# A change to a kernel

A Trainium2 kernel in raw Bass. Each change is traced through the code before it is run; then its result is given, and at the end why.

## The kernel

This version passes the check below. Parts that the changes do not touch are left out, as marked.

~~~python
from contextlib import ExitStack
import concourse.bass as bass
from concourse import mybir
F32 = mybir.dt.float32
F16 = mybir.dt.float16
BF16 = mybir.dt.bfloat16
I32 = mybir.dt.int32
ACT = mybir.ActivationFunctionType
ALU = mybir.AluOpType
AX = mybir.AxisListType
ds = bass.ds
P = 128
D = 256
KB = D // P
HW = 64
S = HW * HW
NT = S // P
GT = 4
# ... lines 19 to 41 left out
def semaphore(nc, name):
    IN_USE.append(nc.alloc_semaphore(name))
    return IN_USE[-1]
def clear_semaphores(nc):
    nc.clear_and_free_semaphores(IN_USE)
    IN_USE.clear()
    nc.all_engine_barrier()
def make_identities(nc, ident32, ident16):
    ident_zero = semaphore(nc, "ident_zero")
    ident_done = semaphore(nc, "ident_done")
    with nc.Block() as block:
        @block.gpsimd
        def _(pool):
            pool.memset(ident32[:, :], 0.0).then_inc(ident_zero, 1)
            pool.memset(ident16[:, :], 0.0).then_inc(ident_zero, 1)
            pool.wait_ge(ident_zero, 2)
            for m in (ident32, ident16):
                pool.affine_select(out=m[:, :], in_=m[:, :], compare_op=ALU.not_equal, fill=1.0,
                                   base=0, pattern=[[-1, P]], channel_multiplier=1).then_inc(ident_done, 1)
            pool.wait_ge(ident_done, 2)
def load_and_split_tokens(nc, x_dram, w_dram, temp_dram, ident32, xc, xp, xh, xl, rstd, tau, wh, wl):
    MO = 3 * D // P
    ctx = ExitStack()
    with ctx:
        sb = lambda name, shape, dt: ctx.enter_context(nc.sbuf_tensor(name, shape, dt))
        ps = lambda name, shape: ctx.enter_context(nc.psum_tensor(name, shape, F32))
        sem = lambda name: semaphore(nc, name)
        XQ = 4
        QC = S // XQ
        wn = sb("wn", [P, MO, D], F32)
        wt = sb("wt", [P, KB, 3 * D], F32)
        wmean = sb("wmean", [P, MO], F32)
        xstats = sb("xstats", [P, NT, 6], F32)
        mv = sb("mv", [P, NT, 2], F32)
        sd = sb("sd", [P, NT], F32)
        eps = sb("eps", [P, 1], F32)
        ptx = [ps(f"ptx{i}", [P, 2, D]) for i in range(3)]
        ptw = [ps(f"ptw{i}", [P, 4, P]) for i in range(2)]
        w_in = sem("w_in")
        t_in = sem("t_in")
        x_in = [sem(f"x_in{i}") for i in range(XQ)]
        w_step = sem("w_step")
        w_cent = sem("w_cent")
        wt_ready = sem("wt_ready")
        wt_used = sem("wt_used")
        wh_ready = sem("wh_ready")
        xp_ready = sem("xp_ready")
        xh_ready = sem("xh_ready")
        xt_ready = sem("xt_ready")
        xt_used = sem("xt_used")
        agg = sem("agg")
# ... lines 93 to 99 stand in the diff
            for q in range(XQ):
                sp.dma_start(xc[:, :, q * QC:(q + 1) * QC],
                             x_dram.rearrange("b (k p) h w -> p (b k) (h w)", p=P)[:, :, q * QC:(q + 1) * QC]
                             ).then_inc(x_in[q], 16)
            sp.dma_start(tau[:, :], temp_dram.rearrange("h a b -> (h a b)").partition_broadcast(P)).then_inc(t_in, 16)
            sp.wait_ge(t_in, 16)
        @block.vector
        def _(dve):
            dve.memset(eps[:, :], LN_C_EPS).then_inc(eps_ready, 1)
            dve.wait_ge(w_in, 16)
            dve.tensor_reduce(wmean[:, :], wn[:, :, :], AX.X, ALU.add).then_inc(w_step, 1)
            dve.wait_ge(w_step, 1)
            dve.tensor_scalar(wmean[:, :], wmean[:, :], -1.0 / D, None, ALU.mult).then_inc(w_step, 1)
            dve.wait_ge(w_step, 2)
            for m in range(MO):
                dve.tensor_scalar(wn[:, m, :], wn[:, m, :], wmean[:, m:m + 1], None, ALU.add).then_inc(w_cent, 1)
            for k in range(KB):
                for i, (m0, m1) in enumerate(((0, 4), (4, MO))):
                    n = 2 * k + i
                    dve.wait_ge(wt_ready, n + 1)
                    dve.tensor_scalar(wt[:, k, m0 * P:m1 * P], ptw[n % 2][:, 0:m1 - m0, :].rearrange("p a b -> p (a b)"),
                                      W_SCALE, None, ALU.mult).then_inc(wt_used, 1)
# ... lines 122 to 130 stand in the diff
                        last = dve.bn_stats(xstats[:, 2 * n + j, :], ptx[n % 3][:, j, :])
                    last.then_inc(xt_used, 1)
            dve.wait_ge(xt_used, NT // 2)
            for t in range(NT):
                last = dve.bn_aggr(mv[:, t, :], xstats[:, t, :])
# ... lines 136 to 142 stand in the diff
            act.activation(wh[:, :, :], wt[:, :, :], ACT.Copy).then_inc(wh_ready, 1)
            for q in range(XQ):
                act.wait_ge(x_in[q], 16)
                for k in range(KB):
                    c = slice(q * QC, (q + 1) * QC)
                    act.activation(xp[:, k, c].rearrange("p (b r i) -> p b r i", b=QC // CHUNK, r=ROWS_PER),
                                   xc[:, k, c].rearrange("p (b i r) -> p b r i", b=QC // CHUNK, r=ROWS_PER),
                                   ACT.Copy).then_inc(xp_ready, 1)
                act.wait_ge(xp_ready, KB * (q + 1))
                act.activation(xh[:, :, c], xp[:, :, c], ACT.Copy).then_inc(xh_ready, 1)
            act.wait_ge(agg, 1)
            act.wait_ge(eps_ready, 1)
            act.activation(sd[:, :], mv[:, :, 1], ACT.Sqrt, bias=eps[:, 0:1]).then_inc(sd_ready, 1)
        @block.tensor
        def _(pe):
            pe.wait_ge(w_cent, MO)
            for k in range(KB):
                for i, (m0, m1) in enumerate(((0, 4), (4, MO))):
                    n = 2 * k + i
                    if n >= 2:
                        pe.wait_ge(wt_used, n - 1)
                    for m in range(m0, m1):
                        last = pe.transpose(ptw[n % 2][:, m - m0, :], wn[:, m, k * P:(k + 1) * P], ident32[:, :])
                    last.then_inc(wt_ready, 1)
            for n in range(NT // 2):
                pe.wait_ge(xp_ready, KB * (n * XQ * 2 // NT + 1))
                if n >= 3:
                    pe.wait_ge(xt_used, n - 2)
                for j in range(2):
                    for k in range(KB):
                        last = pe.transpose(ptx[n % 3][:, j, k * P:(k + 1) * P],
                                            xp[:, k, (2 * n + j) * P:(2 * n + j + 1) * P], ident32[:, :])
                last.then_inc(xt_ready, 1)
def project_qkv(nc, xh, xl, rstd, tau, wh, wl, scratch, qk, vs):
    assert QK_SCALE == W_SCALE
    ctx = ExitStack()
    with ctx:
        sb = lambda name, shape, dt: ctx.enter_context(nc.sbuf_tensor(name, shape, dt))
        ps = lambda name, shape: ctx.enter_context(nc.psum_tensor(name, shape, F32))
        sem = lambda name: semaphore(nc, name)
        QK = 2 * D
        NH2 = 2 * HEADS
        qs, ks = qk[:, :, :, 0:2 * DH], qk[:, :, :, 2 * DH:4 * DH]
        part = lambda n: scratch[:, n // 2, n % 2 * GT * QK:(n % 2 + 1) * GT * QK].rearrange("p (t c) -> p t c", t=GT)
        raw = [part(u) for u in range(2)]
        vraw = [sb(f"vraw{u}", [P, GT, D], F32) for u in range(2)]
        sq = [part(2 + u) for u in range(2)]
        ss = sb("ss", [P, GT, NH2], F32)
        nrm = sb("nrm", [P, GT, NH2], F32)
        inv = sb("inv", [P, GT, NH2], F32)
# ... lines 193 to 205 left out
        block = ctx.enter_context(nc.Block())
        @block.tensor
        def _(pe):
            with pe.Fori(0, NT // 2) as it:
                for u in range(2):
                    tile = it * 2 + u
                    pe.wait_ge(qkv_taken, tile + 1)
                    first, last_of = {}, {}
                    n = 0
                    for k in range(KB):
                        for xx, ww in ((xh, wh), (xl, wh), (xh, wl)):
                            lhs = xx[:, k, ds(tile * P, P)]
                            pe.matmul(pqk[u][:, :], lhs, ww[:, k, 0:QK], start=(n == 0), stop=(n == 5))
                            last = pe.matmul(pv[u][:, 0:D], lhs, ww[:, k, QK:QK + D], start=(n == 0), stop=(n == 5))
                            n += 1
                    last.then_inc(qkv_ready, 1)
# ... lines 222 to 284 left out
        def _(pool):
            pool.wait_ge(ones_set, 1)
            with pool.Fori(0, NG // 2) as it:
                for u in range(2):
                    g = it * 2 + u
                    for t in range(GT):
# ... lines 291 to 294 left out
                        for dst, src, hi, lo in ((qs, rv[:, 0], 0, DH), (ks, rv[:, 1], DH, 0), (vs, vv, 0, DH)):
                            row = dst[:, ds(g * GT + t, 1), :, :].squeeze(1)
                            last = pool.tensor_tensor(row[:, :, lo:lo + DH], src, row[:, :, hi:hi + DH], ALU.subtract)
                    last.then_inc(raw_free[u], 2)
def attention(nc, qk, vs, tau, ident16, aout, sorted_dram):
    ctx = ExitStack()
    with ctx:
        sb = lambda name, shape, dt: ctx.enter_context(nc.sbuf_tensor(name, shape, dt))
        ps = lambda name, shape, dt=F32: ctx.enter_context(nc.psum_tensor(name, shape, dt))
        sem = lambda name: semaphore(nc, name)
# ... lines 305 to 348 left out
        block = ctx.enter_context(nc.Block())
# ... lines 350 to 352 left out
        def pairs_of_chunks(eng, step):
            with eng.Fori(0, HEADS * NCH // 2 - 1) as it:
# ... lines 355 to 359 left out
        def _(pool):
            def low(c, g):
                pool.wait_ge(prob_ready, c * NGRP + g + 1)
                p, l = prob[g % PBUF], plow[g % PBUF]
                pool.tensor_tensor(l[:, DVE_COLS:GC], p[:, DVE_COLS:GC], high(p)[:, DVE_COLS:GC],
                                   ALU.subtract).then_inc(lowp_ready, 1)
# ... lines 366 to 450 left out
        def _(dve):
# ... lines 452 to 466 left out
            def low(c, g):
                dve.wait_ge(prob_ready, c * NGRP + g + 1)
                p, l = prob[g % PBUF], plow[g % PBUF]
                dve.tensor_tensor(l[:, 0:DVE_COLS], p[:, 0:DVE_COLS], high(p)[:, 0:DVE_COLS],
                                  ALU.subtract).then_inc(low_ready, 1)
# ... lines 472 to 503 left out
        def _(pe):
# ... lines 505 to 516 left out
            def times_v(c, g, u):
                pe.wait_ge(low_ready, c * NGRP + g + 1)
                pe.wait_ge(lowp_ready, c * NGRP + g + 1)
                for i in range(GROUP):
                    v = vs[:, g * GROUP + i, ds(c // NCH, 1), 0:VN].squeeze(1)
                    for j in range(SPT):
                        cols = slice(i * CHUNK + j * P, i * CHUNK + (j + 1) * P)
# ... lines 524 to 555 left out
E_N = 8
TOP = 2
ET = 256
EH = ET // P
MAXT = (TOP * S + E_N * (ET - 1)) // ET
ROWS = MAXT * ET
BIG = 1e30
def turn_and_split_weights(nc, name, weights, ident32):
    N = len(weights)
    ctx = ExitStack()
    with ctx:
# ... lines 567 to 570 left out
        w_in = [semaphore(nc, name + f"w_in{i}") for i in range(N)]
        turned = semaphore(nc, name + "turned")
        scaled = semaphore(nc, name + "scaled")
        high_ready = semaphore(nc, name + "high_ready")
        low_ready = semaphore(nc, name + "low_ready")
        block = ctx.enter_context(nc.Block())
        @block.sync
        def _(sp):
            for i, (w_dram, _, _, _, _) in enumerate(weights):
                sp.dma_start(wn[i][:, :, :], w_dram.rearrange("(m p) c -> p m c", p=P)).then_inc(w_in[i], 16)
        @block.tensor
        def _(pe):
            for i, (_, rows, cols, _, _) in enumerate(weights):
                pe.wait_ge(w_in[i], 16)
                for k in range(cols // P):
                    for m in range(rows // P):
                        last = pe.transpose(pt[i][:, k * rows + m * P:k * rows + (m + 1) * P],
                                            wn[i][:, m, k * P:(k + 1) * P], ident32[:, :])
                last.then_inc(turned, 1)
        @block.vector
        def _(dve):
            for i, (_, rows, cols, _, _) in enumerate(weights):
                dve.wait_ge(turned, i + 1)
                dve.tensor_scalar(wt[i][:, :, :], pt[i][:, 0:rows * cols // P].rearrange("p (k r) -> p k r", r=rows),
                                  W_SCALE, None, ALU.mult).then_inc(scaled, 1)
            for i, (_, _, _, high, _) in enumerate(weights):
                dve.wait_ge(scaled, i + 1)
                dve.tensor_copy(high, wt[i][:, :, :]).then_inc(high_ready, 1)
            for i, (_, _, _, high, low) in enumerate(weights):
                dve.wait_ge(high_ready, i + 1)
                dve.tensor_tensor(low, wt[i][:, :, :], high, ALU.subtract).then_inc(low_ready, 1)
            dve.wait_ge(low_ready, N)
def project_attention(nc, x_dram, w_dram, aout, ident32, tok, stats):
    ctx = ExitStack()
    with ctx:
        sb = lambda name, shape, dt: ctx.enter_context(nc.sbuf_tensor(name, shape, dt))
        ps = lambda name, shape: ctx.enter_context(nc.psum_tensor(name, shape, F32))
        sem = lambda name: semaphore(nc, name)
# ... lines 609 to 624 left out
        block = ctx.enter_context(nc.Block())
# ... lines 626 to 628 left out
        def _(sp):
            src = x_dram.rearrange("b (k p) h w -> p (b k) (h w)", p=P)
            with sp.Fori(0, NG // 2) as it:
                for u in range(2):
                    sp.wait_ge(x_used, it * 2 + u + 1)
                    sp.dma_start(xg[u][:, :, :], src[:, :, ds((it * 2 + u) * GT * P, GT * P)]).then_inc(x_in[u], 16)
        @block.scalar
        def _(act):
            for q in range(AQ):
                act.activation(ah[:, :, q * AC:(q + 1) * AC], aout[:, :, q * AC:(q + 1) * AC], ACT.Copy).then_inc(ah_ready, 1)
            with act.Fori(0, NG // 2) as it:
                for u in range(2 * GT):
                    tile = it * (2 * GT) + u
                    act.wait_ge(pe_ready, tile + 1)
                    act.sem_inc(x_going, 1)
                    act.activation(tok[:, ds(tile, 1), :].squeeze(1), px[u % 2][:, 0:D], ACT.Copy).then_inc(x_taken, 1)
        @block.vector
        def _(dve):
            for q in range(AQ):
                dve.wait_ge(ah_ready, q + 1)
                dve.tensor_tensor(al[:, :, q * AC:(q + 1) * AC], aout[:, :, q * AC:(q + 1) * AC],
                                  ah[:, :, q * AC:(q + 1) * AC], ALU.subtract).then_inc(al_ready, 1)
# ... lines 651 to 682 left out
def token_norm(nc, name, stats, eps_value, mean, rstd):
    ctx = ExitStack()
    with ctx:
# ... lines 686 to 689 left out
        aggregated = semaphore(nc, name + "aggregated")
        rooted = semaphore(nc, name + "rooted")
        out = semaphore(nc, name + "out")
        block = ctx.enter_context(nc.Block())
        @block.vector
        def _(dve):
            dve.memset(eps[:, :], eps_value)
            for t in range(NT):
                last = dve.bn_aggr(mv[:, t, :], stats[:, t, :])
            last.then_inc(aggregated, 1)
            dve.wait_ge(aggregated, 1)
            dve.tensor_copy(mean[:, :], mv[:, :, 0]).then_inc(out, 1)
            dve.wait_ge(rooted, 1)
            dve.reciprocal(rstd[:, :], sd[:, :]).then_inc(out, 1)
            dve.wait_ge(out, 2)
        @block.scalar
        def _(act):
            act.wait_ge(aggregated, 1)
            act.activation(sd[:, :], mv[:, :, 1], ACT.Sqrt, bias=eps[:, 0:1]).then_inc(rooted, 1)
def logits_and_rows(nc, name, tok, mean, rstd, gate_dram, gate_by_expert, ident32, logits, rows16, add_norm):
    NX = 4
    ctx = ExitStack()
    with ctx:
        sb = lambda n, shape, dt: ctx.enter_context(nc.sbuf_tensor(name + n, shape, dt))
        ps = lambda n, shape: ctx.enter_context(nc.psum_tensor(name + n, shape, F32))
        sem = lambda n: semaphore(nc, name + n)
        gate = sb("gate", [P, KB, E_N], F32)
# ... lines 717 to 728 left out
        block = ctx.enter_context(nc.Block())
        @block.sync
        def _(sp):
            with nc.allow_non_contiguous_dma(reason="the gate's few weights"):
                src = gate_dram.rearrange("e (k p) -> p k e", p=P) if gate_by_expert else \
                    gate_dram.rearrange("(k p) e -> p k e", p=P)
                for k in range(KB):
                    sp.dma_start(gate[:, k, :], src[:, k, :]).then_inc(gate_in, 16)
            sp.wait_ge(gate_in, 16 * KB)
        @block.vector
        def _(dve):
            def norm(t, u):
# ... lines 741 to 743 left out
                dve.tensor_scalar(xn[u][:, :], x, mean[:, ds(t, 1)], rstd[:, ds(t, 1)],
                                  ALU.subtract, ALU.mult).then_inc(xn_ready, 1)
# ... lines 746 to 748 left out
                dve.tensor_copy(rows16[:, ds(t, 1), 0:D].squeeze(1), xn[u][:, :]).then_inc(hi_ready, 1)
            def take(t, u):
                dve.wait_ge(multiplied, t + 3)
                dve.tensor_copy(logits[:, ds(t, 1), :].squeeze(1), pl[u % 2][:, 0:E_N]).then_inc(taken, 1)
# ... lines 753 to 763 left out
        def _(pe):
# ... lines 765 to 770 left out
            def mult(t, u):
                pe.wait_ge(xt_ready, t + 3)
                pe.wait_ge(taken, t + 1)
                for k in range(KB):
                    last = pe.matmul(pl[u % 2][:, 0:E_N], xt[u % 2][:, k * P:(k + 1) * P], gate[:, k, :],
# ... lines 776 to 790 left out
        def _(act):
            act.sem_inc(xt_ready, 2)
            with act.Fori(0, NT // 2) as it:
                for u in range(2):
                    t = it * 2 + u
                    act.wait_ge(turned, t + 1 + NX)
                    act.wait_ge(multiplied, t + 1)
                    act.activation(xt[u][:, :], pt[u][:, 0:D], ACT.Copy).then_inc(xt_ready, 1)
        @block.gpsimd
        def _(pool):
            pool.sem_inc(lo_ready, NX)
            with pool.Fori(0, NT // NX) as it:
                for u in range(NX):
                    t = it * NX + u
                    row = rows16[:, ds(t, 1), :].squeeze(1)
                    pool.wait_ge(hi_ready, t + 1)
                    pool.tensor_tensor(row[:, D:2 * D], xn[u][:, :], row[:, 0:D], ALU.subtract).then_inc(lo_ready, 1)
def make_routing_constants(nc, below, ones, steps, first, tile_no):
    made = semaphore(nc, "rc_set")
    with nc.Block() as block:
        @block.gpsimd
        def _(pool):
            pool.memset(ones[:, :], 1.0).then_inc(made, 1)
            pool.wait_ge(made, 1)
            pool.affine_select(out=below[:, :], in_=ones[:, :], compare_op=ALU.is_gt, fill=0.0, base=0,
                               pattern=[[1, P]], channel_multiplier=-1).then_inc(made, 1)
            pool.iota(steps[:, :], pattern=[[ET, S // ET]], base=0, channel_multiplier=0,
                      allow_small_or_imprecise_dtypes=True).then_inc(made, 1)
            pool.iota(first[:, :], pattern=[[-1, E_N]], base=E_N, channel_multiplier=0,
                      allow_small_or_imprecise_dtypes=True).then_inc(made, 1)
            pool.iota(tile_no[:, :], pattern=[[1, MAXT]], base=0, channel_multiplier=0,
                      allow_small_or_imprecise_dtypes=True).then_inc(made, 1)
            pool.wait_ge(made, 5)
def route(nc, name, logits, by_probs, gate_bias_dram, consts, weights, slots, tile_expert):
    below, ones, steps, first, tile_no = consts
    ctx = ExitStack()
    with ctx:
        sb = lambda n, shape, dt=F32: ctx.enter_context(nc.sbuf_tensor(name + n, shape, dt))
        sem = lambda n: semaphore(nc, name + n)
        A = [P, NT, E_N]
# ... lines 831 to 833 left out
        hot = [sb(f"hot{i}", A) for i in range(TOP)]
        best = [sb(f"best{i}", [P, NT]) for i in range(TOP)]
# ... lines 836 to 838 left out
        cnt = sb("cnt", [P, E_N])
        over = sb("over", [P, E_N, S // ET])
        tiles = [sb(f"tiles{i}", [P, E_N]) for i in range(2)]
        start = sb("start", [P, E_N])
        stop = sb("stop", [P, E_N])
        past = sb("past", [P, MAXT, E_N])
        owner = sb("owner", [P, MAXT])
        bias = sb("bias", [P, E_N])
# ... lines 847 to 853 left out
        block = ctx.enter_context(nc.Block())
        @block.sync
        def _(sp):
            if gate_bias_dram is not None:
                sp.dma_start(bias[:, :], gate_bias_dram.partition_broadcast(P)).then_inc(bias_in, 16)
                sp.wait_ge(bias_in, 16)
        @block.vector
        def _(dve):
# ... lines 862 to 873 left out
            if by_probs:
                link(dve.tensor_reduce(r1[:, :], logits[:, :, :], AX.X, ALU.max))
                marks["shifted"] = link(dve.tensor_tensor(val[:, :, :], logits[:, :, :], per_tile(r1), ALU.subtract))
# ... lines 877 to 880 left out
            for i in range(TOP):
# ... lines 882 to 897 left out
            else:
                marks["gap"] = link(dve.tensor_tensor(r1[:, :], best[1][:, :], best[0][:, :], ALU.subtract))
# ... lines 900 to 904 left out
            link(dve.tensor_copy(tot[0][:, :, :], pt[:, 0:NT * E_N].rearrange("p (t e) -> p t e", e=E_N)))
# ... lines 906 to 912 left out
            OV = [P, E_N, S // ET]
# ... lines 914 to 918 left out
            while d < E_N:
                dve.tensor_copy(tiles[1 - b][:, 0:d], tiles[b][:, 0:d])
                link(dve.tensor_tensor(tiles[1 - b][:, d:E_N], tiles[b][:, d:E_N], tiles[b][:, 0:E_N - d], ALU.add))
                b, d = 1 - b, 2 * d
            link(dve.tensor_copy(stop[:, :], tiles[b][:, :]))
            link(dve.tensor_tensor(start[:, :], stop[:, :], cnt[:, :], ALU.subtract))
            link(dve.tensor_scalar(start[:, :], start[:, :], float(ET), None, ALU.mult))
            OW = [P, MAXT, E_N]
            link(dve.tensor_tensor(past[:, :, :], tile_no[:, :].unsqueeze(2).broadcast_to(OW),
                                   stop[:, :].unsqueeze(1).broadcast_to(OW), ALU.is_ge))
            link(dve.tensor_reduce(owner[:, :], past[:, :, :], AX.X, ALU.add))
            link(dve.tensor_scalar(tile_expert[:, :], owner[:, :], float(E_N - 1), None, ALU.min))
            link(dve.tensor_tensor(tmp[:, :, :], pc[:, 0:NT * E_N].rearrange("p (t e) -> p t e", e=E_N), per_expert(start),
                                   ALU.add))
            link(dve.tensor_tensor(tmp[:, 1:NT, :], tmp[:, 1:NT, :], incl[:, 0:NT - 1, :], ALU.add))
            for i in range(TOP):
                link(dve.tensor_tensor(tmp2[:, :, :], tmp[:, :, :], hot[i][:, :, :], ALU.mult))
                link(dve.tensor_reduce(r1[:, :], tmp2[:, :, :], AX.X, ALU.add))
                link(dve.tensor_copy(slots[i][:, :], r1[:, :]))
        @block.scalar
        def _(act):
            if by_probs:
                act.wait_ge(step, marks["shifted"])
                act.activation(val[:, :, :], val[:, :, :], ACT.Exp).then_inc(exped, 1)
            else:
                act.wait_ge(step, marks["gap"])
                act.activation(r1[:, :], r1[:, :], ACT.Exp).then_inc(exped, 1)
        @block.tensor
        def _(pe):
            m = mask[:, :, :].rearrange("p t e -> p (t e)")
            pe.wait_ge(step, marks["mask"])
            pe.matmul(pt[:, 0:NT * E_N], ones[:, :], m, start=True, stop=True)
            pe.matmul(pc[:, 0:NT * E_N], below[:, :], m, start=True, stop=True).then_inc(summed, 1)
def experts(nc, name, F, w1, shared, rows16, slots, w1_dram, b1_dram, w2_dram, b2_dram, sorted_dram, y_dram, tile_expert, ident16, ident32):
    NF = F // P
    ctx = ExitStack()
    with ctx:
        sb = lambda n, shape, dt: ctx.enter_context(nc.sbuf_tensor(name + n, shape, dt))
        ps = lambda n, shape, dt=F32: ctx.enter_context(nc.psum_tensor(name + n, shape, dt))
        sem = lambda n: semaphore(nc, name + n)
        w1h, w1l = w1[:, :, 0], w1[:, :, 1]
        w2h = sb("w2h", [P, E_N, NF, D], F16)
        w2l = sb("w2l", [P, E_N, NF, D], F16)
        b1t = sb("b1t", [P, E_N, NF], F32)
        b2t = sb("b2t", [P, E_N, D], F32)
        with ExitStack() as c2:
            WC = KB * F
            stg = [c2.enter_context(nc.sbuf_tensor(name + f"stg{u}", [P, WC], F32)) for u in range(3)]
            b1n = c2.enter_context(nc.sbuf_tensor(name + "b1n", [E_N * NF, P], F32))
            pb = c2.enter_context(nc.psum_tensor(name + "pb", [P, 512], F32))
            w_in = [semaphore(nc, name + f"w_in{u}") for u in range(3)]
            b_in = semaphore(nc, name + "b_in")
            b_turned = semaphore(nc, name + "b_turned")
# ... lines 972 to 978 stand in the diff
            parts += [(w2_dram[e].rearrange("(n p) d -> p n d", p=P), w2h[:, e], w2l[:, e], NF, D) for e in range(E_N)]
            parts += [w1_part(e) for e in range(shared, E_N)]
            @block.gpsimd
            def _(pool):
# ... lines 983 to 990 stand in the diff
                sp.dma_start(b2t[:, :, :].rearrange("p e d -> p (e d)"), b2_dram.rearrange("e d -> (e d)")
                             .partition_broadcast(P)).then_inc(b_in, 16)
                for i, (src, _, _, a, b) in enumerate(parts):
                    if i >= 3:
                        sp.wait_ge(split, i - 2)
                    sp.dma_start(stg[i % 3][:, :].rearrange("p (a b) -> p a b", b=b), src).then_inc(w_in[i % 3], 16)
            @block.scalar
# ... lines 998 to 1005 stand in the diff
            def _(dve):
                dve.wait_ge(b_turned, 1)
                dve.tensor_copy(b1t[:, :, :], pb[:, 0:E_N * NF].rearrange("p (e n) -> p e n", n=NF)).then_inc(bstep, 1)
                for i, (_, hi, lo, a, b) in enumerate(parts):
                    dve.wait_ge(scaled, i + 1)
                    dve.scalar_tensor_tensor(out=lo, in0=stg[i % 3][:, :].rearrange("p (a b) -> p a b", b=b),
                                             scalar=W_SCALE, in1=hi, op0=ALU.mult, op1=ALU.subtract).then_inc(split, 1)
                dve.wait_ge(bstep, 1)
            @block.tensor
            def _(pe):
                pe.wait_ge(b_in, 32)
                pe.transpose(pb[:, 0:E_N * NF], b1n[:, :], ident32[0:E_N * NF, 0:E_N * NF]).then_inc(b_turned, 1)
        xr = [sb(f"xr{u}", [P, EH, 2 * D], F16) for u in range(2)]
        xT = [sb(f"xT{u}", [P, 2 * KB, ET], F16) for u in range(2)]
        b1c = [sb(f"b1c{u}", [P, NF], F32) for u in range(2)]
        hf = [sb(f"hf{u}", [P, ET], F32) for u in range(4)]
        hh = [sb(f"hh{u}", [P, NF, ET], F16) for u in range(2)]
        hl = [sb(f"hl{u}", [P, NF, ET], F16) for u in range(2)]
        yo = [sb(f"yo{u}", [P, EH, D], F32) for u in range(2)]
        px = [ps(f"px{u}", [P, 2 * KB, ET], F16) for u in range(2)]
        ph = [ps(f"ph{u}", [P, 512]) for u in range(4)]
        py = [ps(f"py{u}", [P, 512]) for u in range(2)]
        x_in = [sem(f"x_in{u}") for u in range(2)]
        turned = sem("turned")
        xt_ready = sem("xt_ready")
        h_ready = sem("h_ready")
        act_ready = sem("act_ready")
        b1_ready = sem("b1_ready")
        hh_ready = sem("hh_ready")
        hl_ready = sem("hl_ready")
        y_ready = sem("y_ready")
        y_taken = sem("y_taken")
        y_out = [sem(f"y_out{u}") for u in range(2)]
        block = ctx.enter_context(nc.Block())
        BODY = (MAXT - 2) // 2 * 2
        def pipelined(eng, step, *args):
            with eng.Fori(0, BODY // 2) as it:
                for u in range(2):
                    step(it * 2 + u, u, it, True, True, *args)
            for i in range(BODY, MAXT):
                step(i, i % 2, i // 2, i + 1 < MAXT, i + 2 < MAXT, *args)
        def expert_of(eng, reg, i):
            eng.reg_load(reg, tile_expert[0:1, ds(i, 1)])
            return the_expert(eng, reg)
        def the_expert(eng, reg):
            return eng.snap(reg, min_val=0, max_val=E_N - 1)
        @block.sync
        def _(sp):
            def load(i, u):
                sp.wait_ge(turned, i + 1)
                sp.dma_start(xr[u][:, :, :], sorted_dram[ds(i * ET, ET), :].rearrange("(h p) c -> p h c", p=P)
                             ).then_inc(x_in[u], 16)
            def step(i, u, it, one_more, two_more):
                if two_more:
                    load(i + 2, u)
            for u in range(2):
                sp.sem_inc(y_out[u], 16)
                load(u, u)
            pipelined(sp, step)
        @block.tensor
        def _(pe):
# ... lines 1067 to 1087 left out
            def second(i, u):
                e = the_expert(pe, regs[u])
                for h in range(EH):
                    pe.wait_ge(y_taken, i * EH + h + 1)
                    to = py[h % 2][:, 0:D]
                    c = slice(h * P, (h + 1) * P)
# ... lines 1094 to 1170 left out
        def _(pool):
            def lows(i, u):
                for f in range(NF):
                    pool.wait_ge(hh_ready, i * NF + f + 1)
                    pool.tensor_tensor(hl[u][:, f, :], hf[(u * NF + f) % 4][:, :], hh[u][:, f, :],
                                       ALU.subtract).then_inc(hl_ready, 1)
            def step(i, u, it, one_more, two_more):
                if one_more:
                    lows(i + 1, 1 - u)
            pool.sem_inc(hl_ready, 4)
            lows(0, 0)
            pipelined(pool, step)
def combine_experts(nc, name, tok, slots, weights, y_dram, stats, ident32, out_dram):
# ... lines 1184 to 1186 left out
    with ctx:
# ... lines 1188 to 1191 left out
        arrived = [semaphore(nc, name + f"arrived{b}") for b in range(NB)]
        added = semaphore(nc, name + "added")
        turned = semaphore(nc, name + "turned")
        taken = semaphore(nc, name + "taken")
        stored = semaphore(nc, name + "stored")
        block = ctx.enter_context(nc.Block())
        @block.gpsimd
        def _(pool):
            for n in range(NT * TOP):
                if n >= NB:
                    pool.wait_ge(added, n - NB + 1)
                pool.indirect_dma_start(out=got[n % NB][:, :], out_offset=None, in_=y_dram,
                                        in_offset=bass.IndirectOffsetOnAxis(ap=slots[n % TOP][:, n // TOP:n // TOP + 1], axis=0)
                                        ).then_inc(arrived[n % NB], 16)
        @block.vector
        def _(dve):
            for n in range(NT * TOP):
                t = n // TOP
                dve.wait_ge(arrived[n % NB], 16 * (n // NB + 1))
                if n:
                    dve.wait_ge(added, n)
                dve.scalar_tensor_tensor(out=tok[:, t, :], in0=got[n % NB][:, :], scalar=weights[n % TOP][:, t:t + 1],
                                         in1=tok[:, t, :], op0=ALU.mult, op1=ALU.add).then_inc(added, 1)
                if out_dram is None and n % TOP == TOP - 1:
                    dve.wait_ge(added, n + 1)
                    dve.bn_stats(stats[:, t, :], tok[:, t, :])
# ... lines 1218 to 1220 left out
        def _(pe):
            for n in range(PAIRS):
                pe.wait_ge(added, 2 * TOP * (n + 1))
                if n >= 2:
                    pe.wait_ge(taken, n - 1)
                for k in range(KB):
                    for j in range(2):
                        last = pe.transpose(pt[n % 2][:, k, j * P:(j + 1) * P], tok[:, 2 * n + j, k * P:(k + 1) * P],
                                            ident32[:, :])
                last.then_inc(turned, 1)
        @block.scalar
        def _(act):
            for n in range(PAIRS):
                act.wait_ge(turned, n + 1)
                act.activation(outc[:, :, n * 256:(n + 1) * 256], pt[n % 2][:, :, :], ACT.Copy).then_inc(taken, 1)
        @block.sync
        def _(sp):
            Q = 8
            dst = out_dram.rearrange("b (k p) h w -> p (b k) (h w)", p=P)
            for q in range(Q):
                sp.wait_ge(taken, (q + 1) * PAIRS // Q)
                c = slice(q * S // Q, (q + 1) * S // Q)
                sp.dma_start(dst[:, :, c], outc[:, :, c]).then_inc(stored, 16)
            sp.wait_ge(stored, 16 * Q)
def moe(nc, name, tok, F, by_probs, gate, gate_by_expert, gate_bias, w1, b1, w2, b2, sorted_dram, y_dram,
        ident16, ident32, consts, add_norm, stats, out_dram):
    ctx = ExitStack()
    with ctx:
        sb = lambda n, shape, dt=F32: ctx.enter_context(nc.sbuf_tensor(name + n, shape, dt))
        weights = [sb(f"share{i}", [P, NT]) for i in range(TOP)]
        slots = [sb(f"slot{i}", [P, NT], I32) for i in range(TOP)]
        tile_expert = sb("tile_expert", [P, MAXT], I32)
        w1_halves = sb("w1", [P, E_N, 2, KB, F], F16)
        shared = E_N - -(-NT * 2 * D // (2 * KB * F))
        if shared > 0:
            rows16 = w1_halves[:, shared:E_N].rearrange("p e i k f -> p (e i k f)").rearrange("p (t c) -> p t c", t=NT)
        else:
            shared = E_N
            rows16 = sb("rows16", [P, NT, 2 * D], F16)
        with nc.sbuf_tensor(name + "mean", [P, NT], F32) as mean, nc.sbuf_tensor(name + "rstd", [P, NT], F32) as rstd, \
                nc.sbuf_tensor(name + "logits", [P, NT, E_N], F32) as logits:
            token_norm(nc, name + "n", stats, LN_T_EPS, mean, rstd)
            logits_and_rows(nc, name + "l", tok, mean, rstd, gate, gate_by_expert, ident32, logits, rows16, add_norm)
            route(nc, name + "r", logits, by_probs, gate_bias, consts, weights, slots, tile_expert)
        experts(nc, name + "e", F, w1_halves, shared, rows16, slots, w1, b1, w2, b2, sorted_dram, y_dram, tile_expert, ident16, ident32)
        combine_experts(nc, name + "c", tok, slots, weights, y_dram, stats, ident32, out_dram)
M_KEYS = S // 4
# ... lines 1268 to 1270 left out
def tokens_to_channels(nc, name, tok, mean, rstd, bias_dram, ident32, xc):
    NX = 4
    ctx = ExitStack()
    with ctx:
        sb = lambda n, shape, dt=F32: ctx.enter_context(nc.sbuf_tensor(name + n, shape, dt))
        sem = lambda n: semaphore(nc, name + n)
# ... lines 1277 to 1287 left out
        block = ctx.enter_context(nc.Block())
        @block.sync
        def _(sp):
            sp.dma_start(bias[:, :], bias_dram.partition_broadcast(P)).then_inc(bias_in, 16)
        @block.vector
        def _(dve):
            dve.wait_ge(bias_in, 16)
            with dve.Fori(0, NT // NX) as it:
                for u in range(NX):
                    t = it * NX + u
                    x = tok[:, ds(t, 1), :].squeeze(1)
                    dve.wait_ge(turned, t + 1)
                    dve.wait_ge(added, t + 1)
                    dve.tensor_scalar(xn[u][:, :], x, mean[:, ds(t, 1)], rstd[:, ds(t, 1)],
                                      ALU.subtract, ALU.mult).then_inc(xn_ready, 1)
                    dve.wait_ge(xn_ready, t + 1)
                    dve.tensor_tensor(x, x, bias[:, :], ALU.add).then_inc(biased, 1)
        @block.gpsimd
        def _(pool):
            pool.sem_inc(added, NX)
            with pool.Fori(0, NT // NX) as it:
                for u in range(NX):
                    t = it * NX + u
                    x = tok[:, ds(t, 1), :].squeeze(1)
                    pool.wait_ge(biased, t + 1)
                    pool.sem_inc(pool_going, 1)
                    pool.tensor_tensor(x, x, xn[u][:, :], ALU.add).then_inc(added, 1)
        @block.tensor
        def _(pe):
            pe.sem_inc(turned, NX)
            with pe.Fori(0, NT // NX) as it:
                for u in range(NX):
                    t = it * NX + u
                    pe.wait_ge(xn_ready, t + 1)
                    pe.wait_ge(taken, t + 1)
                    for k in range(KB):
                        last = pe.transpose(pt[u % 2][:, k * P:(k + 1) * P], xn[u][:, k * P:(k + 1) * P], ident32[:, :])
                    last.then_inc(turned, 1)
        @block.scalar
        def _(act):
            act.sem_inc(taken, 2)
            with act.Fori(0, NT // NX) as it:
                for u in range(NX):
                    t = it * NX + u
                    act.wait_ge(turned, t + 1 + NX)
                    act.sem_inc(going, 1)
                    act.activation(xc[:, :, ds(t * P, P)], pt[u % 2][:, 0:D].rearrange("p (k s) -> p k s", k=KB),
                                   ACT.Copy).then_inc(taken, 1)
def keys_and_queries(nc, xc, tw, pw, gw, tb_dram, pb_dram, gb_dram, qh, ql, kh, kl, gh, gl):
    ctx = ExitStack()
    with ctx:
        sb = lambda n, shape, dt=F32: ctx.enter_context(nc.sbuf_tensor("kq_" + n, shape, dt))
        sem = lambda n: semaphore(nc, "kq_" + n)
        xh = sb("xh", [P, KB, S], F16)
        xl = sb("xl", [P, KB, S], F16)
        half = sb("half", [P, KB, HW // 2, HW])
        xp = sb("xp", [P, KB, M_KEYS])
# ... lines 1345 to 1356 left out
        xh_ready = sem("xh_ready")
        xl_ready = sem("xl_ready")
# ... lines 1359 to 1368 left out
        block = ctx.enter_context(nc.Block())
        XQ = 4
        XC = S // XQ
        JQ = S // CHUNK
        @block.sync
        def _(sp):
            with nc.allow_non_contiguous_dma(reason="one bias for a partition"):
                sp.dma_start(tbias[:, :], tb_dram.rearrange("(p a) -> p a", a=1)).then_inc(b_in, 16)
                sp.dma_start(pbias[:, :], pb_dram.rearrange("(p a) -> p a", a=1)).then_inc(b_in, 16)
            sp.dma_start(gbias[:, :], gb_dram.partition_broadcast(P)).then_inc(b_in, 16)
        @block.scalar
        def _(act):
            for q in range(XQ):
                act.activation(xh[:, :, q * XC:(q + 1) * XC], xc[:, :, q * XC:(q + 1) * XC], ACT.Copy).then_inc(xh_ready, 1)
# ... lines 1383 to 1395 left out
        def _(dve):
# ... lines 1397 to 1400 left out
            dve.tensor_tensor(xp[:, :, :], cols[:, :, :, 0], cols[:, :, :, 1], ALU.max).then_inc(pooled, 1)
            dve.wait_ge(pooled, 2)
            dve.tensor_copy(xph[:, :, :], xp[:, :, :]).then_inc(p_halves, 1)
            dve.wait_ge(p_halves, 1)
            dve.tensor_tensor(xpl[:, :, :], xp[:, :, :], xph[:, :, :], ALU.subtract).then_inc(p_halves, 1)
            for q in range(XQ):
                dve.wait_ge(xh_ready, q + 1)
                dve.tensor_tensor(xl[:, :, q * XC:(q + 1) * XC], xc[:, :, q * XC:(q + 1) * XC],
                                  xh[:, :, q * XC:(q + 1) * XC], ALU.subtract).then_inc(xl_ready, 1)
# ... lines 1410 to 1418 left out
            dve.tensor_tensor(gl[:, :, :], gf[:, :, :], gh[:, :, :], ALU.subtract).then_inc(gstep, 1)
# ... lines 1420 to 1422 left out
            dve.tensor_tensor(kl[:, :], phf[:, :], kh[:, :], ALU.subtract).then_inc(gstep, 1)
            with dve.Fori(0, JQ // 2) as it:
                for u in range(2):
# ... lines 1426 to 1431 left out
                    dve.tensor_tensor(to(ql), src, to(qh), ALU.subtract).then_inc(ql_ready, 1)
# ... lines 1433 to 1435 left out
        def _(pe):
# ... lines 1437 to 1444 left out
            for m in range(2):
                c = slice(m * 512, (m + 1) * 512)
# ... lines 1447 to 1450 left out
            for m in range(MT):
                c = slice(m * P, (m + 1) * P)
# ... lines 1453 to 1458 left out
            pe.wait_ge(xl_ready, XQ)
            with pe.Fori(0, JQ // 2) as it:
                for u in range(2):
                    j = it * 2 + u
                    pe.wait_ge(ql_ready, j + 1)
                    last = three(pth[u][:, :], [x for k in range(KB) for x in
                                                ((tw[0][:, k, :], xh[:, k, ds(j * CHUNK, CHUNK)]),
                                                 (tw[1][:, k, :], xh[:, k, ds(j * CHUNK, CHUNK)]),
                                                 (tw[0][:, k, :], xl[:, k, ds(j * CHUNK, CHUNK)]))], None)
                    last.then_inc(th_ready, 1)
def nonlocal_attention(nc, qh, ql, kh, kl, gh, gl, zw, ident32, tok, stats):
    ctx = ExitStack()
    with ctx:
        sb = lambda n, shape, dt=F32: ctx.enter_context(nc.sbuf_tensor("na_" + n, shape, dt))
        ps = lambda n, shape: ctx.enter_context(nc.psum_tensor("na_" + n, shape, F32))
        sem = lambda n: semaphore(nc, "na_" + n)
# ... lines 1475 to 1500 left out
        block = ctx.enter_context(nc.Block())
        U = 4
        BODY = (R1 - 3) // U * U
        def pipelined(eng, step):
            with eng.Fori(0, BODY // U) as it:
# ... lines 1506 to 1510 left out
        def _(pe):
            def scores(r, u):
                pe.wait_ge(exp_ready, r + 1)
                q = ds(r * P, P)
                for m in range(2):
                    c = slice(m * 512, (m + 1) * 512)
# ... lines 1517 to 1521 left out
            def turn(r, u):
                pe.wait_ge(exp_ready, r + 3)
                pe.wait_ge(lo_ready, r + 1)
                for m in range(MT):
                    c = slice(m * P, (m + 1) * P)
                    last = pe.transpose(turned[:, c], prob[u % 2][:, c], ident32[:, :])
                last.then_inc(t_ready, 1)
            def times_g(r, u):
                pe.wait_ge(lo_ready, r + 2)
                pe.wait_ge(m3_step, r * 2 + 1)
                for m in range(MT):
                    c = slice(m * P, (m + 1) * P)
# ... lines 1534 to 1588 left out
        def _(dve):
# ... lines 1590 to 1592 left out
            def low(r, u):
                dve.wait_ge(hi_ready, r + 1)
                dve.tensor_tensor(ptl[u % 2][:, :], turned[:, :], pth[u % 2][:, :], ALU.subtract).then_inc(lo_ready, 1)
# ... lines 1596 to 1627 left out
        def _(pool):
            def split(r, u):
# ... lines 1630 to 1634 left out
                pool.tensor_tensor(m3l[u % 2][:, :], m3[u % 2][:, :], m3h[u % 2][:, :], ALU.subtract).then_inc(m3_ready, 1)
# ... lines 1636 to 1641 left out
def layer1_attention(nc, tok, stats, theta_w, theta_b, phi_w, phi_b, g_w, g_b, wz_w, wz_b, ident32):
    ctx = ExitStack()
    with ctx:
# ... lines 1645 to 1658 left out
        with nc.sbuf_tensor("l1_xc", [P, KB, S], F32) as xc:
# ... lines 1660 to 1662 left out
def build(nc, x, w_qkv, w_proj, temperature, router_w, w1_0, b1_0, w2_0, b2_0, theta_w, theta_b, phi_w, phi_b,
# ... lines 1664 to 1667 left out
    with ctx:
# ... lines 1669 to 1674 left out
        first = sb("first", [P, E_N], F32)
# ... lines 1676 to 1682 left out
        with ExitStack() as c2:
# ... lines 1684 to 1688 left out
            with nc.sbuf_tensor("xh", [P, KB, S], F16) as xh, nc.sbuf_tensor("xl", [P, KB, S], F16) as xl, \
                    nc.sbuf_tensor("wh", [P, KB, 3 * D], F16) as wh, nc.sbuf_tensor("wl", [P, KB, 3 * D], F16) as wl:
                xp = qk[:, :, :, :].rearrange("p t h c -> p (t h c)")[:, 0:2 * KB * S].bitcast(F32)
                load_and_split_tokens(nc, x, w_qkv, temperature, ident32, image,
                                      xp.rearrange("p (k s) -> p k s", k=KB), xh, xl, rstd, tau, wh, wl)
                project_qkv(nc, xh, xl, rstd, tau, wh, wl, image, qk, vs)
# ... lines 1695 to 1725 left out
~~~

## The check

Each version is built for the chip and then run in the instruction-level simulator with its race detector on. The run must end, and the outputs must be finite and agree with the reference within bounds. A version can fail by a data race, a semaphore race, a deadlock, NaN or inf, wrong values, a read of memory that it has not written, or a refusal by the build. The simulator fills memory that was never written with NaN and refuses most reads of bytes that still belong to an earlier tile.

## Change 1, to the kernel above

~~~diff
--- before.py
+++ after.py
@@ -93,7 +93,14 @@
         eps_ready = sem("eps_ready")
         sd_ready = sem("sd_ready")
         done = sem("done")
+        xl_ready = sem("xl_ready")
         block = ctx.enter_context(nc.Block())
+        def low_halves(eng, q):
+            c = slice(q * QC, (q + 1) * QC)
+            eng.wait_ge(xh_ready, q + 1)
+            if q and q < XQ - 1:
+                eng.wait_ge(xl_ready, q)
+            eng.tensor_tensor(xl[:, :, c], xp[:, :, c], xh[:, :, c], ALU.subtract).then_inc(xl_ready, 1)
         @block.sync
         def _(sp):
             sp.dma_start(wn[:, :, :], w_dram.rearrange("(m p) c -> p m c", p=P)).then_inc(w_in, 16)
@@ -122,9 +129,8 @@
             dve.wait_ge(wh_ready, 1)
             dve.tensor_tensor(wl[:, :, :], wt[:, :, :], wh[:, :, :], ALU.subtract).then_inc(done, 1)
             for q in range(XQ):
-                dve.wait_ge(xh_ready, q + 1)
-                dve.tensor_tensor(xl[:, :, q * QC:(q + 1) * QC], xp[:, :, q * QC:(q + 1) * QC],
-                                  xh[:, :, q * QC:(q + 1) * QC], ALU.subtract).then_inc(done, 1)
+                if q == XQ - 1:
+                    low_halves(dve, q)
                 for n in range(q * NT // XQ // 2, (q + 1) * NT // XQ // 2):
                     dve.wait_ge(xt_ready, n + 1)
                     for j in range(2):
@@ -136,7 +142,12 @@
             last.then_inc(agg, 1)
             dve.wait_ge(sd_ready, 1)
             dve.reciprocal(rstd[:, :], sd[:, :]).then_inc(done, 1)
-            dve.wait_ge(done, 2 + XQ)
+            dve.wait_ge(done, 2)
+            dve.wait_ge(xl_ready, XQ)
+        @block.gpsimd
+        def _(pool):
+            for q in range(XQ - 1):
+                low_halves(pool, q)
         @block.scalar
         def _(act):
             act.wait_ge(wt_used, 2 * KB)
@@ -972,7 +983,8 @@
             scaled = semaphore(nc, name + "scaled")
             split = semaphore(nc, name + "split")
             bstep = semaphore(nc, name + "bstep")
-            sent = semaphore(nc, name + "sent")
+            PART = NT // (E_N - shared) if shared < E_N else NT
+            sent = [semaphore(nc, name + f"sent{i}") for i in range(NT // PART)]
             block = c2.enter_context(nc.Block())
             w1_part = lambda e: (w1_dram[e].rearrange("(k p) f -> p k f", p=P), w1h[:, e], w1l[:, e], KB, F)
             parts = [w1_part(e) for e in range(shared)]
@@ -983,8 +995,9 @@
                 for t in range(NT):
                     for i in range(TOP):
                         pool.indirect_dma_start(out=sorted_dram, out_offset=bass.IndirectOffsetOnAxis(ap=slots[i][:, t:t + 1], axis=0),
-                                                in_=rows16[:, t, :], in_offset=None).then_inc(sent, 16)
-                pool.wait_ge(sent, 16 * NT * TOP)
+                                                in_=rows16[:, t, :], in_offset=None).then_inc(sent[t // PART], 16)
+                for part in range(NT // PART):
+                    pool.wait_ge(sent[part], 16 * TOP * PART)
             @block.sync
             def _(sp):
                 sp.dma_start(b1n[:, :], b1_dram.rearrange("e (n p) -> (e n) p", p=P)).then_inc(b_in, 16)
@@ -998,8 +1011,8 @@
             def _(act):
                 for i, (_, hi, lo, a, b) in enumerate(parts):
                     act.wait_ge(w_in[i % 3], 16 * (i // 3 + 1))
-                    if i == shared + E_N:
-                        act.wait_ge(sent, 16 * NT * TOP)
+                    if i >= shared + E_N:
+                        act.wait_ge(sent[i - shared - E_N], 16 * TOP * PART)
                     act.activation(hi, stg[i % 3][:, :].rearrange("p (a b) -> p a b", b=b), ACT.Copy,
                                    scale=W_SCALE).then_inc(scaled, 1)
             @block.vector
~~~

### Trace

1. The diff, hunk by hunk.
   - Hunk 1 adds semaphore `xl_ready` and helper `low_halves(eng, q)`, which reads `xp` and `xh`, writes the `xl` columns of quarter q, and waits on `xh_ready` and in some cases on `xl_ready`.
   - Hunk 2 removes the DVE subtraction for every quarter and keeps only q = 3, through the helper.
   - Hunk 3 changes the closing DVE wait to `done` 2 plus `xl_ready` 4, and adds a gpsimd stream for q = 0, 1, 2.
   - Hunk 4 turns `sent` into a list of semaphores, one for each `PART` of token tiles.
   - Hunk 5 makes the scatter DMAs increment `sent[t // PART]` and has Pool wait on each part.
   - Hunk 6 makes ScalarE wait for one part before each late w1 part.

2. Sizes. S = 4096, XQ = 4, QC = 1024, NT = 32, KB = 2. Each `low_halves` covers columns q*1024 to (q+1)*1024 for both k. The four writes to `xl` are disjoint: 0-1023, 1024-2047, 2048-3071 and 3072-4095.

3. Operand legality. `xp`, `xh` and `xl` are SBUF tensors: an F32 view of `qk` and two F16 tensors. The Trainium skill's PSUM page bars GpSimd from PSUM only, and no PSUM operand appears here. An fp32 minus fp16 subtraction into fp16 has the same form as `pool.tensor_tensor(hl[u][:, f, :], ...)`. It is a legal elementwise Pool instruction.

4. Are the inputs written before Pool reads them? ScalarE issues `act.wait_ge(xp_ready, KB * (q + 1))` before the activation that writes `xh` and increments `xh_ready`. When Pool passes `eng.wait_ge(xh_ready, q + 1)`, both `xp` copies of the quarter and its `xh` have completed. For q = 0 that means `xp_ready` 2 and `xh_ready` 1; for q = 2, 6 and 3. All `xh_ready` increments come from ScalarE, a strict FIFO, so the counts name the right quarters. No data race on the inputs.

5. Closing counts. `done` is incremented by the `wl` subtraction and the reciprocal, which is 2. The old constant 2 + XQ contained four subtractions, so 2 is consistent. `xl_ready` gets 3 from Pool and 1 from DVE, and `dve.wait_ge(xl_ready, XQ)` needs all 4. So `xl` is complete before the block ends.

6. Deadlock question for the token block. Pool needs `xh_ready` 1 to 3 and, at q = 1 and q = 2, its own earlier increments. DVE at q = 3 needs `xh_ready` 4 after the `xt_ready` waits for n = 0 to 11. ScalarE's `xh` work depends on `x_in` and on `wt_used`, neither of which waits for the subtractions. PE waits on `xt_used`, which DVE gives after each statistics pair. No cycle forms.

7. Now the increments of `xl_ready` against its waits. The guard is `if q and q < XQ - 1:`.
   - Pool q = 0: no wait on `xl_ready`; increment.
   - Pool q = 1: `wait_ge(xl_ready, 1)`; increment.
   - Pool q = 2: `wait_ge(xl_ready, 2)`; increment.
   - DVE q = 3: the guard is false, so no wait on `xl_ready`; increment.
   
   The question is whether DVE's increment can arrive while Pool still has waits 1 and 2 ahead.

8. What orders DVE's increment? It waits for `xh_ready` 4, from ScalarE, and before that for `xt_ready` 1 to 12, from PE. PE's path goes through `xp_ready`, `xt_used` and `wt_used`. None of these depends on a Pool instruction of this block. In the other direction, Pool's waits do not gate anything DVE does before q = 3; only the last `dve.wait_ge(xl_ready, XQ)` looks at Pool's work, and it stands after DVE's own increment.

9. A legal schedule. Pool is delayed in q = 0, the value still 0. ScalarE finishes all four `xh` quarters, PE finishes twelve transposes, and DVE runs q = 3, so `xl_ready` becomes 1. Pool's wait for 1 at q = 1 is then met by DVE's increment, although Pool's q = 0 subtraction is unfinished. Likewise at q = 2: values 1 from Pool and 1 from DVE make 2 without Pool's second. So two different increments can meet one wait, and the increment is unordered with the wait.

10. Does this damage data? The slices are disjoint and the final wait needs all four, so the values in `xl` stay right. The fault lies in the semaphore order alone: Pool's two waits and DVE's one increment share `xl_ready` with no ordering path between them. That the usual timing has Pool finish early does not create such a path.

11. Scatter hunks. With F = 1024, shared = 8 - ceil(16384 / 4096) = 4, and `PART` = 32 / 4 = 8, with four semaphores. One expert of `w1` holds 2*2*1024 = 4096 elements and one token row 512, so expert 4 + j overlays tiles 8j to 8j + 7 exactly. Scatter t = 0 increments `sent[0]`, t = 15 `sent[1]`, t = 31 `sent[3]`; each reaches 16*2*8 = 256, the value that `16 * TOP * PART` names.

12. The late parts have index i = shared + E_N + j, from 12 to 15, since 4 early w1 parts and 8 w2 parts precede them. ScalarE waits `sent[j]` in full before it writes `hi` of expert 4 + j. DVE's write of `lo` waits for `scaled`, so it follows. A full count means that all the DMAs of the part have landed, as the Trainium skill's DMA page states for complete increments. With shared = 8, `PART` = 32, one semaphore exists and no index reaches the wait. The value of F is not printed; a width that does not divide this way is not shown, so no failure is charged here.

13. Weighing. The scatter split closes for the plain widths, and the data in `xl` is ordered. The open fault is `xl_ready`: Pool's waits for 1 and 2 can be met by DVE's unordered increment. It is a property of the ordering graph, so a race detector meets it on every schedule. The forecast is a semaphore race in the token block.

Verdict before the run: it fails with a semaphore race (chance of passing: 8 in 100).

### Result

The version failed with a semaphore race.

~~~text
SemaphoreRace: DVE (I-167) increments semaphore 122:xl_ready from 3 to 4 and is not ordered after Pool (I-223)'s wait for it >= 1, which can be met by Pool (I-220) (incremented it to 1) and also by this update: on hardware the wait may pass after either.
~~~

## Trying a fix

Step 9 found it: DVE's I-167 is the q = 3 update of semaphore 122, I-220 is Pool's q = 0 update, and I-223 is Pool's q = 1 wait. "From 3 to 4" is only this run's order. The guard must give DVE wait 3, which also cures Pool's wait for 2.

~~~diff
--- before.py
+++ after.py
@@ -99,5 +99,5 @@
             c = slice(q * QC, (q + 1) * QC)
             eng.wait_ge(xh_ready, q + 1)
-            if q and q < XQ - 1:
+            if q:
                 eng.wait_ge(xl_ready, q)
             eng.tensor_tensor(xl[:, :, c], xp[:, :, c], xh[:, :, c], ALU.subtract).then_inc(xl_ready, 1)
~~~

At q = 3 DVE waits for `xl_ready` 3, which only Pool's three increments can supply, so its own increment is ordered after those that Pool's waits for 1 and 2 count. Pool needs only `xh_ready` 1 to 3 and its own updates, so no cycle forms. The closing total stays 4. The remaining risk is the scatter split, which rests on the unprinted `F`, and anything the first error hid. Chance of passing: 92 in 100.

The patched version passed the check.

The run confirms that DVE's wait for 3 orders its increment; the patched version was not run on a chip. The patch adds more order than the data needs and gives up the overlap of DVE's last quarter with Pool's three. "Must give DVE wait 3" is too strong: counting that quarter on `done`, with the closing waits at 3 and 3, would also do. No run tested the scatter hunks alone.

## Why change 1 failed

The rule that decides the case: an increment that a wait does not count, but that could also meet it, must be ordered after that wait or after the increments that the wait counted. The message names the missing order; the patched version supplies the second kind.

In the first passing kernel DVE made all four subtractions on `done`, and its only wait on `done` came after all of them.

By the code, only the checker objects: Pool's q = 1 and q = 2 work reads nothing that an earlier quarter wrote, and `dve.wait_ge(xl_ready, XQ)` still needs all four. No version here was run on a chip.

The trace in hindsight. Steps 7 to 9 decided it.

Step 9 is false in "PE finishes twelve transposes": twelve is the number of `xt_ready` increments, each after 2 * KB = 4 transposes, so 48. The argument does not need that number.

Steps 11 and 12 took F = 1024 as a guess; step 12 said that the width is not printed. The arithmetic that follows (shared 4, `PART` 8, 256 per semaphore, indices 12 to 15) recounts correctly. The patched version leaves the scatter code alone and passed, which settles that doubt for the simulator at the widths it ran. No second fault showed.

To carry over. When work that increments one semaphore is split between two engines, check for each intermediate wait whether the other engine's increment is ordered after it, or after the increments that it counts; disjoint data and a correct final count do not supply that order.
